# A change to a kernel

A Trainium2 kernel in Tile. Each change is traced through the code before it is run; then its result is given, and at the end why.

## The inputs

From the reference program:

~~~python
kernel_name = 'mk_recurrent_d2_jaxref_r4_4890a3'
~~~

The reference program's inputs, by name, type and shape:

~~~text
L0_attn_x: float32 [4, 1024, 512]
L0_attn_Wqkv: float32 [512, 1536]
L0_attn_bqkv: float32 [1536]
L0_attn_Wout: float32 [512, 512]
L0_attn_bout: float32 [512]
L0_attn_slopes: float32 [16]
L0_ffn_w_fc: float32 [2048, 512]
L0_ffn_w_proj: float32 [512, 2048]
L1_attn_wq: float32 [512, 512]
L1_attn_wk: float32 [512, 512]
L1_attn_wv: float32 [512, 512]
L1_attn_wo: float32 [512, 512]
L1_ffn_wq_gate: int32 [1408, 512]
L1_ffn_s_gate: float32 [1408]
L1_ffn_wq_up: int32 [1408, 512]
L1_ffn_s_up: float32 [1408]
L1_ffn_wq_down: int32 [512, 1408]
L1_ffn_s_down: float32 [512]
~~~

## The kernel

This version passes the check below. Parts that the changes do not touch are left out, as marked.

~~~python
# ... lines 1 to 4 stand in the diff
import concourse.tile as tile
from concourse import mybir
from concourse.masks import make_identity
# ... lines 8 to 13 stand in the diff
P = 128
B, N, D = 4, 1024, 512
NT = B * N
H, HD = 16, 32
KD = D // P
NTILE = NT // P
BLK = 512
TPB = BLK // P
NBLK = NT // BLK
FF0 = 2048
FF1 = 1408
NH1 = FF1 // P
QB = 128.0
QEPS = 1e-6
@with_exitstack
def kernel_body(ctx, tc, ins, out):
# ... lines 30 to 46 stand in the diff
    nc.vector.memset(ones, 1.0)
    eps5 = const.tile([P, 1], F32, tag="eps5", name="eps5")
# ... lines 49 to 54 stand in the diff
    def moments(pool, src, dst, name):
        n = src.shape[1] // 512
        bs = pool.tile([P, n, 6], F32, tag=f"bs{n}", name=f"bs_{name}")
        for c in range(n):
            nc.vector.bn_stats(bs[:, c, :], src[:, c * 512 : (c + 1) * 512])
        nc.vector.bn_aggr(dst, bs.rearrange("p c s -> p (c s)"))
    def inv_std(v, eps):
        nc.scalar.activation(v, v, AF.Sqrt, bias=eps)
        nc.vector.reciprocal(v, v)
    def transpose_to(dst, src, name, on_scalar):
        t = tr(f"tr_{name}")
        for k in range(4):
            nc.tensor.transpose(t[:, k, :], src[:, k * P : (k + 1) * P], ident)
        if on_scalar:
            nc.scalar.copy(dst, t)
        else:
            nc.vector.tensor_copy(dst, t)
    with ExitStack() as es:
        wp = es.enter_context(tc.tile_pool(name="a0w", bufs=1, reuse_waits="tile"))
        p2 = es.enter_context(tc.tile_pool(name="a0", bufs=2, reuse_waits="tile"))
        xt = {}
        def load_x(blk):
            for i in range(TPB):
                t = blk * TPB + i
                xt[t] = p2.tile([P, D], F32, tag="x", name=f"x0_{t}", bufs=6)
                nc.sync.dma_start(out=xt[t], in_=x_t[t])
        load_x(0)
        wqkv = []
        for k in range(KD):
            w = wp.tile([P, 3 * D], F32, tag=f"wqkv{k}", name=f"wqkv{k}")
            nc.sync.dma_start(out=w, in_=ins["Wqkv"][k * P : (k + 1) * P, :])
            wqkv.append(w)
        bqk = wp.tile([P, 8], F32, tag="bqk", name="bqk")
        nc.sync.dma_start(out=bqk, in_=ins["bqk"])
        vb = wp.tile([P, D], F32, tag="vb", name="vb")
        nc.sync.dma_start(out=vb, in_=ins["bv"].partition_broadcast(P))
        slb = wp.tile([P, H], F32, tag="slb", name="slb")
        nc.sync.dma_start(out=slb, in_=ins["slopes"].partition_broadcast(P))
        slp = wp.tile([P, 4], F32, tag="slp", name="slp")
        nc.sync.dma_start(out=slp, in_=ins["slopes_p"])
        bdmask = wp.tile([P, P], F32, tag="bdmask", name="bdmask")
        nc.sync.dma_start(out=bdmask, in_=ins["c_bdmask"])
        kj = wp.tile([P, 1], F32, tag="kj", name="kj")
        nc.sync.dma_start(out=kj, in_=ins["c_kj"])
        boutb = wp.tile([P, D], F32, tag="boutb", name="boutb")
        nc.sync.dma_start(out=boutb, in_=ins["bout"].partition_broadcast(P))
        wout = wp.tile([P, KD, D], F32, tag="wout", name="wout")
        nc.sync.dma_start(out=wout, in_=ins["Wout"].rearrange("(k p) n -> p k n", p=P))
        dec = wp.tile([P, H, P], F32, tag="dec", name="dec")
        qdec = wp.tile([P, 4, P], F32, tag="qdec", name="qdec")
        kdec = wp.tile([P, H], F32, tag="kdec", name="kdec")
        blkdec = wp.tile([P, 4], F32, tag="blkdec", name="blkdec")
        with tc.tile_pool(name="decw", bufs=1) as dp:
            cst = dp.tile([P, 3, P], F32, tag="cst", name="cst")
            nc.sync.dma_start(out=cst, in_=ins["c_decay"])
            nc.vector.tensor_scalar(slb, slb, -1.0, None, ALU.mult)
            nc.vector.tensor_scalar(slp, slp, -1.0, None, ALU.mult)
            for h in range(H):
                nc.scalar.activation(dec[:, h, :], cst[:, 0, :], AF.Exp, scale=slb[:, h : h + 1])
            nc.vector.tensor_tensor(
                dec, dec, cst[:, 1, None, :].to_broadcast([P, H, P]), ALU.mult
            )
            for g in range(4):
                nc.scalar.activation(qdec[:, g, :], cst[:, 2, :], AF.Exp, scale=slp[:, g : g + 1])
            nc.scalar.activation(kdec, slb, AF.Exp, scale=kj)
            nc.scalar.activation(blkdec, slp, AF.Exp, scale=float(P))
        state = [wp.tile([P, TPB + 1, P], F32, tag=f"st{g}", name=f"state{g}") for g in range(4)]
        def prep(blk):
            st = st0[blk]
            xnT = p2.tile([P, KD, BLK], F32, tag="xnT", name=f"xnT0_{blk}")
            for i in range(TPB):
                t = blk * TPB + i
                moments(p2, xt[t], st[:, i, 0:2], f"a{t}")
            inv_std(st[:, :, 1], eps5)
            for i in range(TPB):
                t = blk * TPB + i
                xn = p2.tile([P, D], F32, tag="xn", name=f"xn0_{t}")
                nc.vector.tensor_scalar(
                    xn, xt.pop(t), st[:, i, 0:1], st[:, i, 1:2], ALU.subtract, ALU.mult
                )
                moments(p2, xn, st[:, i, 2:4], f"b{t}")
                transpose_to(xnT[:, :, i * P : (i + 1) * P], xn, f"x0_{t}", True)
            inv_std(st[:, :, 3], eps6)
            return xnT
        def values(blk, xnT):
            v = p2.tile([P, TPB, D], F32, tag="v", name=f"v0_{blk}", bufs=1)
            for i in range(TPB):
                a = acc(f"v0ps_{blk}_{i}")
                for k in range(KD):
                    nc.tensor.matmul(
                        a, lhsT=xnT[:, k, i * P : (i + 1) * P], rhs=wqkv[k][:, 2 * D : 3 * D],
                        start=(k == 0), stop=(k == KD - 1),
                    )
                nc.vector.tensor_tensor(v[:, i, :], a, vb, ALU.add)
            return v
        def project(blk, g, xnT, v):
            nm = f"{blk}_{g}"
            qT = p2.tile([P, BLK], F32, tag="qT", name=f"qT0_{nm}")
            kT = p2.tile([P, BLK], F32, tag="kT", name=f"kT0_{nm}")
            for which, dst in ((1, kT), (0, qT)):
                a = acc(f"qk0_{nm}_{which}")
                c0 = which * D + g * P
                for k in range(KD):
                    nc.tensor.matmul(
                        a, lhsT=wqkv[k][:, c0 : c0 + P], rhs=xnT[:, k, :],
                        start=(k == 0), stop=(k == KD - 1),
                    )
                b0 = which * 4 + g
                nc.scalar.activation(dst, a, AF.Identity, bias=bqk[:, b0 : b0 + 1])
            qd = p2.tile([P, TPB, P], F32, tag="qd", name=f"qd0_{nm}")
            nc.gpsimd.tensor_tensor(
                qd, qT.rearrange("p (c i) -> p c i", i=P),
                qdec[:, g, None, :].to_broadcast([P, TPB, P]), ALU.mult,
            )
            kps = tr(f"k0t_{nm}")
            for i in range(TPB):
                nc.tensor.transpose(kps[:, i, :], kT[:, i * P : (i + 1) * P], ident)
            kd = p2.tile([P, TPB, P], F32, tag="kd", name=f"kd0_{nm}")
            nc.vector.tensor_tensor(
                kd.rearrange("p c (r d) -> p c r d", d=HD),
                kps.rearrange("p c (r d) -> p c r d", d=HD),
                kdec[:, None, 4 * g : 4 * g + 4, None].to_broadcast([P, TPB, 4, HD]),
                ALU.mult,
            )
            u = acc(f"u0_{nm}")
            for i in range(TPB):
# ... lines 181 to 186 left out
            if not fresh:
                nc.gpsimd.tensor_copy(s[:, 0, :], s[:, TPB, :])
            nc.vector.tensor_tensor(
                s[:, 1:, :], u.rearrange("p (c e) -> p c e", e=P),
                bdmask[:, None, :].to_broadcast([P, TPB, P]), ALU.mult,
            )
            for i in range(1 if fresh else 0, TPB):
                nc.vector.scalar_tensor_tensor(
                    s[:, i + 1, :], s[:, i, :], blkdec[:, g : g + 1], s[:, i + 1, :],
                    ALU.mult, ALU.add,
                )
            return qT, kT, qd
        def attend(blk, g, v, qT, kT, qd):
            nm = f"{blk}_{g}"
            fresh = blk % 2 == 0
            pts = []
            for pair in range(2):
                sc = big(f"sc0_{nm}_{pair}")
                for rr in range(2):
                    r0 = (2 * pair + rr) * HD
                    for i in range(TPB):
                        nc.tensor.matmul(
                            sc[:, rr, i * P : (i + 1) * P],
                            lhsT=kT[r0 : r0 + HD, i * P : (i + 1) * P],
                            rhs=qT[r0 : r0 + HD, i * P : (i + 1) * P],
                            start=True, stop=True,
                        )
                pt = p2.tile([P, 2, TPB, P], F32, tag="pt", name=f"pt0_{nm}_{pair}", bufs=3)
                h0 = 4 * g + 2 * pair
                for rr in range(2):
                    nc.vector.tensor_tensor(
                        pt[:, rr], sc[:, rr].rearrange("p (c i) -> p c i", i=P),
                        dec[:, h0 + rr, None, :].to_broadcast([P, TPB, P]), ALU.mult,
                    )
                pts.append(pt)
            o = acc(f"o0_{nm}")
            for i in range(TPB):
                cols = slice(i * P, (i + 1) * P)
                first = fresh and i == 0
                if not first:
                    nc.tensor.matmul(
                        o[:, cols], lhsT=state[g][:, i, :], rhs=qd[:, i, :], start=True, stop=False
                    )
                for r in range(4):
                    h = 4 * g + r
                    nc.tensor.matmul(
                        o[r * HD : (r + 1) * HD, cols],
                        lhsT=v[:, i, h * HD : (h + 1) * HD], rhs=pts[r // 2][:, r % 2, i, :],
                        start=first, stop=True,
                    )
            oT = p2.tile([P, BLK], F32, tag="oT", name=f"oT0_{nm}", bufs=5)
            nc.scalar.copy(oT, o)
            return oT
        def output(blk, oTs):
            for i in range(TPB):
                a = acc(f"wo0_{blk}_{i}")
# ... lines 243 to 247 left out
                nc.vector.tensor_tensor(xs[blk * TPB + i], a, boutb, ALU.add)
        xnT = prep(0)
        for blk in range(NBLK):
            if blk + 1 < NBLK:
                load_x(blk + 1)
            v = values(blk, xnT)
            nxt = project(blk, 0, xnT, v)
            oTs = []
            xnT_next = None
            for g in range(4):
                cur = nxt
                if g < 3:
                    nxt = project(blk, g + 1, xnT, v)
                elif blk + 1 < NBLK:
                    xnT_next = prep(blk + 1)
                oTs.append(attend(blk, g, v, *cur))
            output(blk, oTs)
            xnT = xnT_next
    with ExitStack() as es:
        wp = es.enter_context(tc.tile_pool(name="f0w", bufs=1, reuse_waits="tile"))
        p2 = es.enter_context(tc.tile_pool(name="f0", bufs=2, reuse_waits="tile"))
        nfc, npj = KD, FF0 // P
        wfc = [wp.tile([P, FF0], F32, tag=f"wfc{k}", name=f"wfc{k}") for k in range(nfc)]
        wpj = [wp.tile([P, 4, D], F32, tag=f"wpj{k}", name=f"wpj{k}") for k in range(npj // 4)]
# ... lines 272 to 278 left out
        def ternarize(tiles, name):
            part = wp.tile([P, 4], F32, tag=f"part_{name}", name=f"part_{name}")
            for k, w in enumerate(tiles):
                nc.vector.tensor_reduce(
                    part[:, k : k + 1], w, AX.X, ALU.add, apply_absolute_value=True
                )
            tot = acc(f"tot_{name}")
            nc.tensor.matmul(tot[:, :4], lhsT=ones, rhs=part, start=True, stop=True)
            gam = wp.tile([P, 4], F32, tag=f"gam_{name}", name=f"gam_{name}")
            nc.vector.tensor_reduce(gam[:, 0:1], tot[:, :4], AX.X, ALU.add)
            nc.vector.tensor_scalar(gam[:, 0:1], gam[:, 0:1], 1.0 / (FF0 * D), None, ALU.mult)
            nc.vector.tensor_scalar(gam[:, 1:2], gam[:, 0:1], QEPS, 0.5, ALU.add, ALU.mult)
            nc.vector.tensor_scalar(gam[:, 2:3], gam[:, 1:2], -1.0, None, ALU.mult)
            nc.vector.tensor_scalar(gam[:, 3:4], gam[:, 0:1], 1.0 / QB, None, ALU.mult)
            for k, w in enumerate(tiles):
                neg = p2.tile([P, FF0], F32, tag="h", name=f"neg_{name}_{k}", bufs=3)
                nc.vector.tensor_scalar(neg, w, gam[:, 2:3], None, ALU.is_lt)
                nc.vector.scalar_tensor_tensor(w, w, gam[:, 1:2], neg, ALU.is_gt, ALU.subtract)
            return gam[:, 3:4]
        def quantize(xv, gam):
            nc.vector.tensor_reduce(gam[:, 0:1], xv, AX.X, ALU.max, apply_absolute_value=True)
            nc.vector.reciprocal(gam[:, 1:2], gam[:, 0:1])
            nc.vector.tensor_scalar(xv, xv, gam[:, 1:2], QB, ALU.mult, ALU.mult)
            nc.vector.tensor_scalar(xv, xv, QB - QEPS, -QB + QEPS, ALU.min, ALU.max)
        x0 = {}
        def load_x0(t):
            x0[t] = p2.tile([P, D], F32, tag="x", name=f"x0f_{t}", bufs=3)
            nc.sync.dma_start(out=x0[t], in_=x_t[t])
        load_x0(0)
        g_fc = ternarize(wfc, "fc")
        g_pj = ternarize([w.rearrange("p c n -> p (c n)") for w in wpj], "pj")
        def norm_in(t):
            st = st0[t // TPB]
            i = t % TPB
            xq = p2.tile([P, D], F32, tag="xq", name=f"xq_{t}")
            nc.gpsimd.tensor_scalar(
                xq, x0[t], st[:, i, 0:1], st[:, i, 1:2], ALU.subtract, ALU.mult
            )
            nc.vector.tensor_scalar(xq, xq, st[:, i, 2:3], st[:, i, 3:4], ALU.subtract, ALU.mult)
            gam = p2.tile([P, 3], F32, tag="gam1", name=f"gam1_{t}", bufs=3)
            quantize(xq, gam)
            nc.vector.tensor_scalar(gam[:, 2:3], gam[:, 0:1], g_fc, None, ALU.mult)
            xqT = p2.tile([P, KD, P], F32, tag="xqT", name=f"xqT_{t}")
            transpose_to(xqT, xq, f"xq_{t}", True)
            return xqT, gam[:, 2:3]
        def fc(t, xqT, sc):
            h = p2.tile([P, FF0], F32, tag="h", name=f"h_{t}", bufs=3)
            for half in range(2):
                a = big(f"fc_{t}_{half}")
                for c in range(2):
                    c0 = (2 * half + c) * 512
                    for k in range(KD):
                        nc.tensor.matmul(
                            a[:, c, :], lhsT=xqT[:, k, :], rhs=wfc[k][:, c0 : c0 + 512],
                            start=(k == 0), stop=(k == KD - 1),
                        )
                nc.scalar.activation(
                    h[:, half * 1024 : (half + 1) * 1024], a.rearrange("p c n -> p (c n)"),
                    AF.Gelu, scale=sc,
                )
            mv = p2.tile([P, 2], F32, tag="mv", name=f"mv_{t}", bufs=3)
            moments(p2, h, mv, f"h{t}")
            inv_std(mv[:, 1:2], eps6)
            nc.vector.tensor_scalar(h, h, mv[:, 0:1], mv[:, 1:2], ALU.subtract, ALU.mult)
            gam = p2.tile([P, 3], F32, tag="gam2", name=f"gam2_{t}", bufs=3)
            quantize(h, gam)
            nc.vector.tensor_scalar(gam[:, 2:3], gam[:, 0:1], g_pj, 0.5, ALU.mult, ALU.mult)
            return h, gam[:, 2:3]
        def proj(t, h, hsc):
            def hT_of(q):
                hT = p2.tile([P, 4, P], F32, tag="hT", name=f"hT0_{t}_{q}", bufs=4)
                transpose_to(hT, h[:, q * 512 : (q + 1) * 512], f"h_{t}_{q}", q % 2 == 0)
                return hT
            d = acc(f"pj_{t}")
            hT = hT_of(0)
            for q in range(4):
                nxt = hT_of(q + 1) if q < 3 else None
                for c in range(4):
                    nc.tensor.matmul(
                        d, lhsT=hT[:, c, :], rhs=wpj[q][:, c, :],
                        start=(q == 0 and c == 0), stop=(q == 3 and c == 3),
                    )
                hT = nxt
            th = p2.tile([P, D], F32, tag="th", name=f"th0_{t}")
            nc.scalar.activation(th, d, AF.Tanh, scale=hsc)
# ... lines 364 to 369 stand in the diff
            if t + 1 < NTILE:
                load_x0(t + 1)
            hq = fc(t, *cur)
            if t + 1 < NTILE:
                cur = norm_in(t + 1)
            if pending is not None:
# ... lines 376 to 386 stand in the diff
            nc.sync.dma_start(out=W[n], in_=ins[n + "T"].rearrange("(k p) n -> p k n", p=P))
        rot = wp.tile([P, P], F32, tag="rot", name="rot")
# ... lines 389 to 469 stand in the diff
                        a, lhsT=yT[g, qh][:, c0 : c0 + P], rhs=W["wo"][:, g, :],
# ... lines 471 to 526 stand in the diff
        nc.sync.dma_start(out=sg, in_=ins["s_gate"])
        su = wp.tile([P, NH1], F32, tag="su", name="su")
        nc.sync.dma_start(out=su, in_=ins["s_up"])
        sdb = wp.tile([P, D], F32, tag="sdb", name="sdb")
        nc.sync.dma_start(out=sdb, in_=ins["s_down"].partition_broadcast(P))
        sg2 = wp.tile([P, NH1], F32, tag="sg2", name="sg2")
        nc.vector.tensor_scalar(sg2, sg, 0.5, None, ALU.mult)
        sgu = wp.tile([P, NH1], F32, tag="sgu", name="sgu")
        nc.vector.tensor_tensor(sgu, sg2, su, ALU.mult)
        wg, wu, wd = [], [], []
        for c in range(NH1):
            for n, lst in (("gate", wg), ("up", wu)):
                q = p2.tile([P, KD, P], I32, tag="wint", name=f"{n}_int{c}", bufs=4)
                nc.sync.dma_start(
                    out=q,
                    in_=ins[f"wq_{n}T"][:, c * P : (c + 1) * P].rearrange("(k p) n -> p k n", p=P),
                )
                w = wp.tile([P, KD, P], F32, tag=f"w{n}{c}", name=f"w{n}{c}")
                nc.vector.tensor_scalar(w, q, -128.0, None, ALU.add)
                lst.append(w)
        for c in range(NH1):
            q = p2.tile([P, D], I32, tag="wint", name=f"down_int{c}", bufs=4)
            nc.sync.dma_start(out=q, in_=ins["wq_downT"][c * P : (c + 1) * P, :])
# ... lines 550 to 563 stand in the diff
        def gated(blk, xnT):
            hs = []
            for c in range(NH1):
                gu = big(f"gu_{blk}_{c}")
                for n, w in enumerate((wg, wu)):
                    for k in range(KD):
                        nc.tensor.matmul(
                            gu[:, n, :], lhsT=w[c][:, k, :], rhs=xnT[:, k, :],
                            start=(k == 0), stop=(k == KD - 1),
                        )
                h = p2.tile([P, BLK], F32, tag="h", name=f"h1_{blk}_{c}", bufs=14)
                nc.scalar.activation(h, gu[:, 0, :], AF.Tanh, scale=sg2[:, c : c + 1])
                nc.vector.scalar_tensor_tensor(h, h, 1.0, gu[:, 0, :], ALU.add, ALU.mult)
                nc.vector.scalar_tensor_tensor(
                    h, h, sgu[:, c : c + 1], gu[:, 1, :], ALU.mult, ALU.mult
                )
                hs.append(h)
            return hs
        def down(blk, hs):
            for i in range(TPB):
                t = blk * TPB + i
                s = p2.tile([P, D], F32, tag="s", name=f"s1_{t}")
                nc.sync.dma_start(out=s, in_=s1_t[t])
                d = acc(f"dn_{t}")
                for c in range(NH1):
                    nc.tensor.matmul(
                        d, lhsT=hs[c][:, i * P : (i + 1) * P], rhs=wd[c],
                        start=(c == 0), stop=(c == NH1 - 1),
                    )
                th = p2.tile([P, D], F32, tag="th", name=f"th1_{t}")
# ... lines 594 to 600 stand in the diff
            hs = gated(blk, xnT)
            if blk + 1 < NBLK:
                xnT = prep2(blk + 1)
            down(blk, hs)
def _constants():
    f32 = np.float32
    j = np.arange(P)
    diff = j[None, :] - j[:, None]
    decay = np.stack([np.maximum(diff, 0), diff >= 0, np.broadcast_to(j, (P, P))], 1).astype(f32)
    bdmask = (j[:, None] // HD == j[None, :] // HD).astype(f32)
    kj = (P - j).astype(f32)[:, None]
    half, quarter = HD // 2, HD // 4
    rot = np.zeros((P, P), f32)
    inv = (f32(1.0) / f32(10000.0) ** (np.arange(0, HD, 2, dtype=f32) / f32(HD))).astype(f32)
    ang = np.arange(N, dtype=f32)[:, None] * inv[None, :]
    rope = np.zeros((P, 2, N), f32)
    for f in range(P):
        i = f % HD
        if i >= half:
            rope[f, 0] = 1.0
            continue
        low = i < quarter
        rot[f + quarter if low else f - quarter, f] = 1.0
        rope[f, 0] = np.cos(ang[:, i])
        rope[f, 1] = -np.sin(ang[:, i]) if low else np.sin(ang[:, i])
    return {"c_decay": decay, "c_bdmask": bdmask, "c_kj": kj, "c_rot": rot, "c_rope": rope}
def kernel(
    L0_attn_x, L0_attn_Wqkv, L0_attn_bqkv, L0_attn_Wout, L0_attn_bout, L0_attn_slopes,
    L0_ffn_w_fc, L0_ffn_w_proj, L1_attn_wq, L1_attn_wk, L1_attn_wv, L1_attn_wo,
    L1_ffn_wq_gate, L1_ffn_s_gate, L1_ffn_wq_up, L1_ffn_s_up, L1_ffn_wq_down, L1_ffn_s_down,
):
    import concourse.bacc as bacc
    from concourse.bass_utils import run_bass_kernel_spmd
    a = np.asarray
    bqkv = a(L0_attn_bqkv)
    given = {
        "x": a(L0_attn_x).reshape(NT, D),
        "Wqkv": a(L0_attn_Wqkv),
        "bqk": bqkv[: 2 * D].reshape(8, P).T,
        "bv": bqkv[2 * D :],
        "Wout": a(L0_attn_Wout),
        "bout": a(L0_attn_bout),
        "slopes": a(L0_attn_slopes),
        "slopes_p": np.repeat(a(L0_attn_slopes), HD).reshape(4, P).T,
        "w_fcT": a(L0_ffn_w_fc).T,
        "w_projT": a(L0_ffn_w_proj).T,
        "wqT": a(L1_attn_wq).T,
        "wkT": a(L1_attn_wk).T,
        "wvT": a(L1_attn_wv).T,
        "woT": a(L1_attn_wo).T,
        "wq_gateT": a(L1_ffn_wq_gate).T,
        "wq_upT": a(L1_ffn_wq_up).T,
        "wq_downT": a(L1_ffn_wq_down).T,
        "s_gate": a(L1_ffn_s_gate).reshape(NH1, P).T,
        "s_up": a(L1_ffn_s_up).reshape(NH1, P).T,
        "s_down": a(L1_ffn_s_down),
        **_constants(),
    }
    nc = bacc.Bacc("TRN2", target_bir_lowering=False, num_devices=1)
    arrays, ins = {}, {}
    for name, v in given.items():
        v = np.ascontiguousarray(v)
        arrays[f"in_{name}"] = v
        ins[name] = nc.dram_tensor(
            f"in_{name}", v.shape, mybir.dt.from_np(v.dtype), kind="ExternalInput"
        ).ap()
    out = nc.dram_tensor("out", (NT, D), F32, kind="ExternalOutput").ap()
    with tile.TileContext(nc) as tc:
        kernel_body(tc, ins, out)
    r = run_bass_kernel_spmd(nc, [arrays], core_ids=[0])
    return r.results[0]["out"].reshape(B, N, D)
~~~

## The check

Each version is built for the chip and then run in the instruction-level simulator with its race detector on. The run must end, and the outputs must be finite and agree with the reference within bounds. A version can fail by a data race, a semaphore race, a deadlock, NaN or inf, wrong values, a read of memory that it has not written, or a refusal by the build. The simulator fills memory that was never written with NaN and refuses most reads of bytes that still belong to an earlier tile. Tile gives a tile its slot at its first write; tiles of one tag take their slots in the order in which the code first writes them, while other ready work may be reordered; a deadlock over slots is found when the kernel is built.

## Change 1, to the kernel above

~~~diff
--- before.py
+++ after.py
@@ -1,4 +1,5 @@
 import math
+from collections import deque
 from contextlib import ExitStack
 import numpy as np
 import concourse.bass as bass
@@ -8,6 +9,7 @@
 from concourse._compat import with_exitstack
 F32 = mybir.dt.float32
 I32 = mybir.dt.int32
+BF16 = mybir.dt.bfloat16
 AF = mybir.ActivationFunctionType
 ALU = mybir.AluOpType
 AX = mybir.AxisListType
@@ -30,17 +32,18 @@
     nc = tc.nc
     PSUM = bass.MemoryType.PSUM
     const = ctx.enter_context(tc.tile_pool(name="const", bufs=1))
-    xs_pool = ctx.enter_context(tc.tile_pool(name="xs", bufs=1))
-    psum = ctx.enter_context(tc.tile_pool(name="psum", bufs=2, space=PSUM))
     dram = ctx.enter_context(tc.tile_pool(name="dram", bufs=1, space=bass.MemoryType.DRAM))
     x_t = ins["x"].rearrange("(t p) d -> t p d", p=P)
     out_t = out.rearrange("(t p) d -> t p d", p=P)
+    psum = None
     def big(name):
         return psum.tile([P, 2, 512], F32, tag="big", name=name)
     def acc(name):
         return psum.tile([P, 512], F32, tag="acc", name=name)
     def tr(name):
         return psum.tile([P, 4, P], F32, tag="tr", name=name)
+    x1 = dram.tile([NT, D], F32, tag="x1", name="x1")
+    x1_t = x1.rearrange("(t p) d -> t p d", p=P)
     ident = const.tile([P, P], F32, tag="ident", name="ident")
     make_identity(nc, ident)
     ones = const.tile([P, P], F32, tag="ones", name="ones")
@@ -49,6 +52,11 @@
     nc.vector.memset(eps5, 1e-5)
     eps6 = const.tile([P, 1], F32, tag="eps6", name="eps6")
     nc.vector.memset(eps6, 1e-6)
+    layer0 = ctx.enter_context(ExitStack())
+    psum = layer0.enter_context(
+        tc.tile_pool(name="psum0", bufs=2, space=PSUM, reuse_waits="tile")
+    )
+    xs_pool = layer0.enter_context(tc.tile_pool(name="xs", bufs=1, reuse_waits="tile"))
     xs = [xs_pool.tile([P, D], F32, tag=f"xs{t}", name=f"xs{t}") for t in range(NTILE)]
     st0 = [const.tile([P, TPB, 4], F32, tag=f"st0_{i}", name=f"st0_{i}") for i in range(NBLK)]
     st1 = [const.tile([P, TPB, 2], F32, tag=f"st1_{i}", name=f"st1_{i}") for i in range(NBLK)]
@@ -364,6 +372,7 @@
             nc.vector.scalar_tensor_tensor(th, th, 1.0, d, ALU.add, ALU.mult)
             nc.vector.scalar_tensor_tensor(xs[t], th, hsc, xs[t], ALU.mult, ALU.mult)
             nc.gpsimd.tensor_tensor(xs[t], xs[t], x0.pop(t), ALU.add)
+            nc.sync.dma_start(out=x1_t[t], in_=xs[t])
         cur = norm_in(0)
         pending = None
         for t in range(NTILE):
@@ -376,11 +385,17 @@
                 proj(t - 1, *pending)
             pending = hq
         proj(NTILE - 1, *pending)
+    layer0.close()
     s1 = dram.tile([NT, D], F32, tag="s1", name="s1")
     s1_t = s1.rearrange("(t p) d -> t p d", p=P)
     with ExitStack() as es:
+        pp = es.enter_context(
+            tc.tile_pool(name="psuma", bufs=1, space=PSUM, reuse_waits="tile")
+        )
         wp = es.enter_context(tc.tile_pool(name="a1w", bufs=1, reuse_waits="tile"))
         p2 = es.enter_context(tc.tile_pool(name="a1", bufs=2, reuse_waits="tile"))
+        def ring(name):
+            return pp.tile([P, 2, 512], F32, tag="ring", name=name, bufs=3)
         W = {}
         for n in ("wv", "wk", "wq", "wo"):
             W[n] = wp.tile([P, KD, D], F32, tag=n, name=n)
@@ -389,81 +404,91 @@
         nc.sync.dma_start(out=rot, in_=ins["c_rot"])
         cs = wp.tile([P, 2, N], F32, tag="cs", name="cs")
         nc.sync.dma_start(out=cs, in_=ins["c_rope"])
+        onesb = wp.tile([P, P], BF16, tag="onesb", name="onesb")
+        nc.vector.tensor_copy(onesb, ones)
+        identb = wp.tile([P, P], BF16, tag="identb", name="identb")
+        nc.vector.tensor_copy(identb, ident)
+        pieces = []
+        for i in range(2):
+            m3 = wp.tile([P, TPB, P], BF16, tag=f"m3_{i}", name=f"m3_{i}")
+            nc.vector.memset(m3, 0.0)
+            pieces.append(m3)
         TB = N // P
         QKS = 1.0 / math.sqrt(HD)
+        xnTs = {}
         def prep1(b):
             xnT = p2.tile([P, KD, N], F32, tag="xnT", name=f"xnT1_{b}", bufs=1)
+            xnTs[b] = xnT
             for half in range(2):
                 st = st1[2 * b + half]
+                xt = []
                 for i in range(TPB):
                     t = b * TB + half * TPB + i
-                    moments(p2, xs[t], st[:, i, :], f"c{t}")
+                    x = p2.tile([P, D], F32, tag="x", name=f"x1_{t}", bufs=5)
+                    nc.sync.dma_start(out=x, in_=x1_t[t])
+                    moments(p2, x, st[:, i, :], f"c{t}")
+                    xt.append(x)
                 inv_std(st[:, :, 1], eps5)
                 for i in range(TPB):
                     j = half * TPB + i
                     t = b * TB + j
                     xn = p2.tile([P, D], F32, tag="xn", name=f"xn1_{t}")
                     nc.vector.tensor_scalar(
-                        xn, xs[t], st[:, i, 0:1], st[:, i, 1:2], ALU.subtract, ALU.mult
-                    )
-                    transpose_to(xnT[:, :, j * P : (j + 1) * P], xn, f"x1_{t}", i % 2 == 0)
-            return xnT
-        def heads_in(b, g, xnT):
+                        xn, xt[i], st[:, i, 0:1], st[:, i, 1:2], ALU.subtract, ALU.mult
+                    )
+                    tp = ring(f"tr_x1_{t}")[:, 0, :].rearrange("p (k c) -> p k c", c=P)
+                    for k in range(KD):
+                        nc.tensor.transpose(tp[:, k, :], xn[:, k * P : (k + 1) * P], ident)
+                    dst = xnT[:, :, j * P : (j + 1) * P]
+                    if i % 2 == 0:
+                        nc.scalar.copy(dst, tp)
+                    else:
+                        nc.vector.tensor_copy(dst, tp)
+                    yield
+        heads = {}
+        def heads_in(b, g):
             nm = f"{b}_{g}"
+            xnT = xnTs[b]
             v = p2.tile([P, TB, P], F32, tag="v", name=f"v1_{nm}")
+            kT = p2.tile([P, N], F32, tag="wkT", name=f"wkT1_{nm}")
+            qT = p2.tile([P, N], F32, tag="wqT", name=f"wqT1_{nm}")
+            heads[b, g] = v, kT, qT
+            for n, dst in (("wk", kT), ("wq", qT)):
+                for half in range(2):
+                    cols = slice(half * 512, (half + 1) * 512)
+                    a = ring(f"{n}1_{nm}_{half}")
+                    for k in range(KD):
+                        nc.tensor.matmul(
+                            a[:, 0, :], lhsT=W[n][:, k, g * P : (g + 1) * P], rhs=xnT[:, k, cols],
+                            start=(k == 0), stop=(k == KD - 1),
+                        )
+                    raw = p2.tile([P, 512], F32, tag="raw", name=f"raw_{n}_{nm}_{half}")
+                    nc.scalar.copy(raw, a[:, 0, :])
+                    yield
+                    ro = ring(f"rot_{n}_{nm}_{half}")[:, 0, :]
+                    nc.tensor.matmul(ro, lhsT=rot, rhs=raw, start=True, stop=True)
+                    nc.vector.tensor_tensor(dst[:, cols], ro, cs[:, 1, cols], ALU.mult)
+                    nc.vector.tensor_tensor(raw, raw, cs[:, 0, cols], ALU.mult)
+                    nc.vector.tensor_tensor(dst[:, cols], dst[:, cols], raw, ALU.add)
+            yield
             for half in range(2):
-                a = acc(f"v1ps_{nm}_{half}")
+                a = ring(f"v1ps_{nm}_{half}")
                 for i in range(TPB):
                     t0 = (half * TPB + i) * P
                     for k in range(KD):
                         nc.tensor.matmul(
-                            a[:, i * P : (i + 1) * P], lhsT=xnT[:, k, t0 : t0 + P],
+                            a[:, 0, i * P : (i + 1) * P], lhsT=xnT[:, k, t0 : t0 + P],
                             rhs=W["wv"][:, k, g * P : (g + 1) * P],
                             start=(k == 0), stop=(k == KD - 1),
                         )
                 nc.vector.tensor_copy(
-                    v[:, half * TPB : (half + 1) * TPB, :], a.rearrange("p (c e) -> p c e", e=P)
-                )
-            outs = []
-            for n in ("wk", "wq"):
-                dst = p2.tile([P, N], F32, tag=n + "T", name=f"{n}T1_{nm}")
-                for half in range(2):
-                    cols = slice(half * 512, (half + 1) * 512)
-                    a = acc(f"{n}1_{nm}_{half}")
-                    for k in range(KD):
-                        nc.tensor.matmul(
-                            a, lhsT=W[n][:, k, g * P : (g + 1) * P], rhs=xnT[:, k, cols],
-                            start=(k == 0), stop=(k == KD - 1),
-                        )
-                    raw = p2.tile([P, 512], F32, tag="raw", name=f"raw_{n}_{nm}_{half}")
-                    nc.scalar.copy(raw, a)
-                    ro = tr(f"rot_{n}_{nm}_{half}").rearrange("p a b -> p (a b)")
-                    nc.tensor.matmul(ro, lhsT=rot, rhs=raw, start=True, stop=True)
-                    nc.vector.tensor_tensor(dst[:, cols], ro, cs[:, 1, cols], ALU.mult)
-                    nc.gpsimd.tensor_tensor(raw, raw, cs[:, 0, cols], ALU.mult)
-                    nc.gpsimd.tensor_tensor(dst[:, cols], dst[:, cols], raw, ALU.add)
-                outs.append(dst)
-            return v, outs[0], outs[1]
-        def scores(nm, r, qt, kT, qT):
-            r0 = r * HD
-            sc = big(f"sc1_{nm}")
-            for n in range(2):
-                nc.tensor.matmul(
-                    sc[:, n, :], lhsT=qT[r0 : r0 + HD, qt * P : (qt + 1) * P],
-                    rhs=kT[r0 : r0 + HD, n * 512 : (n + 1) * 512], start=True, stop=True,
-                )
-            scf = sc.rearrange("p a b -> p (a b)")
-            m = p2.tile([P, 4], F32, tag="m", name=f"m_{nm}", bufs=4)
-            nc.vector.tensor_reduce(m[:, 0:1], scf, AX.X, ALU.max)
-            nc.vector.tensor_scalar(m[:, 1:2], m[:, 0:1], -QKS, None, ALU.mult)
-            p = p2.tile([P, N], F32, tag="p", name=f"p_{nm}")
-            nc.scalar.activation(p, scf, AF.Exp, bias=m[:, 1:2], scale=QKS, accum_out=m[:, 2:3])
-            nc.vector.reciprocal(m[:, 3:4], m[:, 2:3])
-            nc.vector.tensor_scalar(p, p, m[:, 3:4], None, ALU.mult)
-            return p
+                    v[:, half * TPB : (half + 1) * TPB, :],
+                    a[:, 0, :].rearrange("p (c e) -> p c e", e=P),
+                )
+                yield
         def wo_out(b, yT):
             for i in range(TB):
-                a = acc(f"wo1_{b}_{i}")
+                a = ring(f"wo1_{b}_{i}")[:, 0, :]
                 qh, c0 = i // 4, (i % 4) * P
                 for g in range(4):
                     nc.tensor.matmul(
@@ -471,56 +496,161 @@
                         start=(g == 0), stop=(g == 3),
                     )
                 so = p2.tile([P, D], F32, tag="so", name=f"so_{b}_{i}")
-                nc.vector.tensor_copy(so, a)
+                nc.scalar.copy(so, a)
                 nc.sync.dma_start(out=s1_t[b * TB + i], in_=so)
-        for b in range(B):
-            xnT = prep1(b)
-            nxt = heads_in(b, 0, xnT)
-            yT = {}
-            for g in range(4):
-                v, kT, qT = nxt
-                units = [(qh, r, qt) for qh in range(2) for r in range(4) for qt in range(4)]
-                queue = []
-                hold = {}
-                def finish(unit, p):
-                    qh, r, qt = unit
-                    nm = f"{b}_{g}_{qh}_{r}_{qt}"
-                    if qt % 2 == 0:
-                        hold["pT"] = p2.tile([P, TB, 2 * P], F32, tag="pT", name=f"pT_{nm}")
-                    pT = hold["pT"]
-                    c0 = (qt % 2) * P
-                    for half in range(2):
-                        transpose_to(
-                            pT[:, half * 4 : half * 4 + 4, c0 : c0 + P],
-                            p[:, half * 512 : (half + 1) * 512], f"p_{nm}_{half}", half == 0,
-                        )
-                    if qt % 2 == 0:
-                        return
-                    if r == 0 and qt == 1:
-                        hold["y"] = acc(f"y_{nm}")
-                    y = hold["y"]
-                    q0 = (qt // 2) * 2 * P
-                    for kb in range(TB):
-                        nc.tensor.matmul(
-                            y[r * HD : (r + 1) * HD, q0 : q0 + 2 * P],
-                            lhsT=v[:, kb, r * HD : (r + 1) * HD], rhs=pT[:, kb, :],
-                            start=(kb == 0), stop=(kb == TB - 1),
-                        )
-                    if r == 3 and qt == 3:
-                        yT[g, qh] = p2.tile([P, 512], F32, tag=f"yT{g}{qh}", name=f"yT_{nm}", bufs=1)
-                        nc.scalar.copy(yT[g, qh], y)
-                for n, unit in enumerate(units):
-                    qh, r, qt = unit
-                    p = scores(f"{b}_{g}_{qh}_{r}_{qt}", r, qh * 4 + qt, kT, qT)
-                    queue.append((unit, p))
-                    if len(queue) > 1:
-                        finish(*queue.pop(0))
-                    if n == 16 and g < 3:
-                        nxt = heads_in(b, g + 1, xnT)
-                while queue:
-                    finish(*queue.pop(0))
-            wo_out(b, yT)
+                yield
+        filler = deque()
+        def fill(n):
+            while n and filler:
+                if next(filler[0], filler) is filler:
+                    filler.popleft()
+                else:
+                    n -= 1
+        def finish(gen):
+            while gen in filler:
+                fill(1)
+        def top(u, j, hp, mx):
+            b, g, qh = u
+            _, kT, qT = heads[b, g]
+            qt, n = j // 2, j % 2
+            sc = ring(f"sq_{b}_{g}_{qh}_{j}_{hp}")
+            q0 = qh * 512 + qt * P
+            for hh in range(2):
+                r = slice((2 * hp + hh) * HD, (2 * hp + hh + 1) * HD)
+                nc.tensor.matmul(
+                    sc[:, hh, :], lhsT=qT[r, q0 : q0 + P], rhs=kT[r, n * 512 : (n + 1) * 512],
+                    start=True, stop=True,
+                )
+            nc.vector.tensor_reduce(mx[:, qt, 2 * hp : 2 * hp + 2, n], sc, AX.X, ALU.max)
+        def split(s, u, mx):
+            nm = p2.tile([P, TPB, 4], F32, tag="nm", name=f"nm_{s}")
+            nc.vector.tensor_reduce(nm, mx, AX.X, ALU.max, negate=True)
+            m3 = pieces[s % 2].rearrange("p q (h c) -> p q h c", c=HD)
+            nc.vector.tensor_copy(m3[:, :, :, 0], nm)
+            nc.vector.tensor_tensor(nm, nm, m3[:, :, :, 0], ALU.subtract)
+            nc.vector.tensor_copy(m3[:, :, :, 1], nm)
+            nc.vector.tensor_tensor(nm, nm, m3[:, :, :, 1], ALU.subtract)
+            nc.vector.tensor_copy(m3[:, :, :, 2], nm)
+        def turn(s):
+            tp = pp.tile([P, TPB, P], BF16, tag="ring", name=f"tr_m_{s}", bufs=3)
+            for i in range(TPB):
+                nc.tensor.transpose(tp[:, i, :], pieces[s % 2][:, i, :], identb)
+            mT = p2.tile([P, TPB * P], BF16, tag="mT", name=f"mT_{s}")
+            nc.scalar.copy(mT, tp.rearrange("p q c -> p (q c)"))
+            return mT
+        def expo(u, kb, hp, mT, pT):
+            b, g, qh = u
+            _, kT, qT = heads[b, g]
+            sc = ring(f"sk_{b}_{g}_{qh}_{kb}_{hp}")
+            rows = [(2 * hp + hh) * HD for hh in range(2)]
+            for hh, r0 in enumerate(rows):
+                nc.tensor.matmul(
+                    sc[:, hh, :], lhsT=kT[r0 : r0 + HD, kb * P : (kb + 1) * P],
+                    rhs=qT[r0 : r0 + HD, qh * 512 : (qh + 1) * 512], start=True, stop=False,
+                )
+            for hh, r0 in enumerate(rows):
+                nc.tensor.matmul(
+                    sc[:, hh, :], lhsT=onesb[r0 : r0 + 3, :], rhs=mT[r0 : r0 + 3, :],
+                    start=False, stop=True,
+                )
+            nc.scalar.activation(pT[:, 2 * hp : 2 * hp + 2, :], sc, AF.Exp, scale=QKS)
+        def values1(u, kb, pT, y):
+            v = heads[u[0], u[1]][0]
+            for h in range(4):
+                r = slice(h * HD, (h + 1) * HD)
+                nc.tensor.matmul(
+                    y[r, :], lhsT=v[:, kb, r], rhs=pT[:, h, :],
+                    start=(kb == 0), stop=(kb == TB - 1),
+                )
+        def sums(z, parts):
+            for n, part in enumerate(parts):
+                for h in range(4):
+                    nc.tensor.matmul(
+                        z[h * HD : (h + 1) * HD, :], lhsT=ones[:, :HD], rhs=part[:, h, :],
+                        start=(n == 0), stop=(n == len(parts) - 1),
+                    )
+        units = [(b, g, qh) for b in range(B) for g in range(4) for qh in range(2)]
+        yTs = {b: {} for b in range(B)}
+        filler.append(prep1(0))
+        filler.append(heads_in(0, 0))
+        fill(1000)
+        mT = None
+        late = None
+        fed = None
+        for s in range(len(units) + 1):
+            new = units[s] if s < len(units) else None
+            old = units[s - 1] if s else None
+            if new and new[2] == 0:
+                if fed is not None:
+                    finish(fed)
+                n = s // 2 + 1
+                if n < 4 * B:
+                    b, g = divmod(n, 4)
+                    if g == 0:
+                        filler.append(prep1(b))
+                    fed = heads_in(b, g)
+                    filler.append(fed)
+            mx = p2.tile([P, TPB, 4, 2], F32, tag="mx", name=f"mx_{s}") if new else None
+            y = pp.tile([P, 512], F32, tag="y", name=f"y_{s}") if old else None
+            held, parts = None, []
+            for j in range(TB + 1):
+                if j < TB:
+                    pT = None
+                    if old:
+                        pT = p2.tile([P, 4, 512], F32, tag="pT", name=f"pT_{s}_{j}", bufs=4)
+                    for hp in range(2):
+                        if new:
+                            top(new, j, hp, mx)
+                        if old:
+                            expo(old, j, 1 - hp, mT, pT)
+                if old and j:
+                    values1(old, j - 1, held, y)
+                if j == TB and new:
+                    split(s, new, mx)
+                if old and j < TB:
+                    if j % 4 == 1:
+                        part = p2.tile([P, 4, 512], F32, tag="part", name=f"part_{s}_{j}", bufs=3)
+                        nc.gpsimd.tensor_tensor(part, held, pT, ALU.add)
+                        parts.append(part)
+                    elif j % 4:
+                        nc.gpsimd.tensor_tensor(parts[-1], parts[-1], pT, ALU.add)
+                    held = pT
+                if late and j == 3:
+                    u, yr, ps = late
+                    z = pp.tile([P, 512], F32, tag="z", name=f"z_{s}")
+                    sums(z, ps)
+                    rz = p2.tile([P, 512], F32, tag="rz", name=f"rz_{s}")
+                    nc.vector.reciprocal(rz, z)
+                    b, g, qh = u
+                    yT = p2.tile([P, 512], F32, tag=f"yT{g}{qh}", name=f"yT_{b}_{g}_{qh}", bufs=1)
+                    nc.vector.tensor_tensor(yT, yr, rz, ALU.mult)
+                    yTs[b][g, qh] = yT
+                    if g == 3 and qh == 1:
+                        filler.appendleft(wo_out(b, yTs[b]))
+                    late = None
+                if j in (0, 2, 4, 5, 7, 8):
+                    fill(2)
+            if old:
+                yr = p2.tile([P, 512], F32, tag="yr", name=f"yr_{s}")
+                nc.scalar.copy(yr, y)
+                late = old, yr, parts
+            if new:
+                mT = turn(s)
+        u, yr, ps = late
+        z = pp.tile([P, 512], F32, tag="z", name="z_last")
+        sums(z, ps)
+        rz = p2.tile([P, 512], F32, tag="rz", name="rz_last")
+        nc.vector.reciprocal(rz, z)
+        b, g, qh = u
+        yT = p2.tile([P, 512], F32, tag=f"yT{g}{qh}", name=f"yT_{b}_{g}_{qh}", bufs=1)
+        nc.vector.tensor_tensor(yT, yr, rz, ALU.mult)
+        yTs[b][g, qh] = yT
+        filler.append(wo_out(b, yTs[b]))
+        fill(1000)
     with ExitStack() as es:
+        psum = es.enter_context(
+            tc.tile_pool(name="psum1", bufs=2, space=PSUM, reuse_waits="tile")
+        )
         wp = es.enter_context(tc.tile_pool(name="f1w", bufs=1, reuse_waits="tile"))
         p2 = es.enter_context(tc.tile_pool(name="f1", bufs=2, reuse_waits="tile"))
         sg = wp.tile([P, NH1], F32, tag="sg", name="sg")
@@ -550,14 +680,19 @@
             w = wp.tile([P, D], F32, tag=f"wd{c}", name=f"wd{c}")
             nc.vector.scalar_tensor_tensor(w, q, -128.0, sdb, ALU.add, ALU.mult)
             wd.append(w)
+        x2 = {}
         def prep2(blk):
             st = st1[blk]
+            for i in range(TPB):
+                t = blk * TPB + i
+                x2[t] = p2.tile([P, D], F32, tag="x", name=f"x2_{t}", bufs=8)
+                nc.sync.dma_start(out=x2[t], in_=x1_t[t])
             xnT = p2.tile([P, KD, BLK], F32, tag="xnT", name=f"xnT2_{blk}")
             for i in range(TPB):
                 t = blk * TPB + i
                 xn = p2.tile([P, D], F32, tag="xn", name=f"xn2_{t}")
                 nc.gpsimd.tensor_scalar(
-                    xn, xs[t], st[:, i, 0:1], st[:, i, 1:2], ALU.subtract, ALU.mult
+                    xn, x2[t], st[:, i, 0:1], st[:, i, 1:2], ALU.subtract, ALU.mult
                 )
                 transpose_to(xnT[:, :, i * P : (i + 1) * P], xn, f"x2_{t}", True)
             return xnT
@@ -594,7 +729,7 @@
                 nc.scalar.activation(th, d, AF.Tanh, scale=0.5)
                 nc.vector.scalar_tensor_tensor(th, th, 1.0, d, ALU.add, ALU.mult)
                 nc.vector.scalar_tensor_tensor(th, th, 0.5, s, ALU.mult, ALU.mult)
-                nc.gpsimd.tensor_tensor(th, th, xs[t], ALU.add)
+                nc.gpsimd.tensor_tensor(th, th, x2.pop(t), ALU.add)
                 nc.sync.dma_start(out=out_t[t], in_=th)
         xnT = prep2(0)
         for blk in range(NBLK):
~~~

### Trace

1. Hunks in order.
   - Imports: adds `deque` and `BF16`.
   - Setup: `psum` becomes late-bound. DRAM tile `x1` [4096,512] is added. `layer0` holds `psum0` (big 2×2, acc 2, tr 2 = 8 banks) and `xs`.
   - Layer-0 FFN: `proj` stores `xs[t]` to `x1_t[t]`, then `layer0.close()`.
   - Layer-1 attention: pool `psuma` has `ring` (3 slots of 2 banks), `y` and `z`. It adds `onesb`, `identb` and two `pieces` tiles. `prep1`, `heads_in` and `wo_out` become generators run through `filler`. Scores are computed twice (`top`, `expo`), and the row maximum enters as three bf16 pieces.
   - Layer-1 FFN: pool `psum1`; `prep2` reloads `x2` from `x1_t`, tag "x", 8 slots.

2. Does anything read `xs` or `psum` after they close? `prep1` and `prep2` now load from `x1_t`, and `down` adds `x2.pop(t)`. `big`, `acc` and `tr` read the enclosing `psum`, rebound to `psum1` before layer-1 FFN use. Attention uses only `pp`. `x1` is written by `nc.sync.dma_start(out=x1_t[t], in_=xs[t])` for every t before any load of it. This closes.

3. PSUM in attention: ring 3×2 banks, `y` 1, `z` 1, total 8. SBUF per partition: weights, tables and constants in `a1w` are about 44,000 B. `a1` holds xnT 16384, x 10240, xn 4096, v/wkT/wqT 24576, raw 4096, so 4096, pT 32768, part 24576, rz 4096, yr 4096, the eight yT 16384, mT 2048 and some small tiles, about 148,000 B. With `const` the sum is about 194,000 B against the roughly 208 KiB the Trainium skill gives, more than 5 KiB clear.

4. Do the accumulation flags in `expo` hold? `sc[:, 0, :]` and `sc[:, 1, :]` are separate 2 KiB banks. Each gets a `start=True` matmul from row group r0, then a `start=False` one from the same r0 with K=3. The second start clears only its own bank, and no bank sees two row groups within a tile. The Trainium skill's PSUM page limits the clear to the bank and the quadrants written, so the four quadrant groups in `y` and `z` are independent as well.

5. Do the three pieces reach the right rows? `m3[:, :, :, c]` is column h*32+c; after the transpose it is partition h*32+c, and `mT[r0 : r0 + 3, :]` reads hi, mid and lo. The other columns were zeroed by `nc.vector.memset(m3, 0.0)`. The transpose has bf16 input and bf16 output with unit step and even runs. `negate=True` is taken as negating the result; the Trainium skill does not say.

6. `part` has 3 slots. Unit s writes parts at j=1 and j=5. `sums` at j=3 of the next unit frees both, after that unit took the third slot at j=1. `pT` has 4 slots: pT_j reuses pT_{j-4}, whose readers were issued by iteration j-3. Both hold.

7. `yT` has one slot per tag. For batch 0, `wo_out` is put at the left of `filler` at s=9, j=3. Fills at j=4,5,7,8 give 8 yields, which are its 8 tiles. The next `yT00` is written at s=10, j=3, after those reads. This closes.

8. `wkT` and `wqT` have the default two slots. Which tiles live together? `units` runs (b,g,qh), and `old = units[s - 1]`. At s=2, `new` is (0,1,0) and `old` is (0,0,1). `top` reads `heads[0,1]`; `expo(old, j, ...)` reads `kT` of `heads[0,0]` for j=0..7. So kT_0 and kT_1 hold both slots throughout s=2.

9. When is kT_2 first written? At s=2, `new[2] == 0`, `finish(fed)` leaves `heads_in(0,1)` done, n=2, and `heads_in(0, 2)` is appended. Fills run at j=0, so `heads_in(0,2)` starts in the same s. Can Tile simply delay its writes until kT_0 is released? That depends on what the delayed instructions hold.

10. Run `fill(2)` at s=2, j=0. First step: ring tile `wk1_0_2_0`, copied to raw_0, released. Second step: ring tile `rot_wk_0_2_0` gets its matmul; its reader `nc.vector.tensor_tensor(dst[:, cols], ro, cs[:, 1, cols], ALU.mult)` is the first write of kT_2 and has no slot. The ring slot stays held, and raw_0 stays held, since the final add into `dst` reads it. The same step issues `wk1_0_2_1`, copied to raw_1, the second and last `raw` slot.

11. At j=1, `top` and `expo` still have two ring slots and proceed. At j=2, after `top` and `expo`, `fill(2)` issues `rot_wk_0_2_1`, whose reader also writes kT_2: a second ring slot is held, and raw_1 with it. Then `wq1_0_2_0` takes the third ring slot. Its reader `nc.scalar.copy(raw, a[:, 0, :])` needs a third `raw` tile, and both `raw` slots wait on kT_2. All three ring slots are now held.

12. Can reordering break it? Ring tiles are first written in code order, so the ring tiles of `expo(old, 3, ...)` through `expo(old, 7, ...)` come after these three. kT_0 is released only after `expo(old, 7, ...)`. The chain is: kT_2 needs kT_0's slot, which needs `expo` at j=3..7, which needs a ring slot, which needs readers that write kT_2 or wait for `raw`. The cycle is closed. Holding back the rotation matmul changes nothing, as later ring tiles may not pass it.

13. Was the earlier trip free of this? At s=0 `old` is None, and `heads_in(0,1)` takes the second, empty slot, so s=2 is the first encounter. The old code called `heads_in(b, g + 1, xnT)` at n=16 of group g, when group g-1 was wholly finished, so two slots sufficed there.

14. Weighing: data paths, bank use, space and accumulation flags close. The slot cycle at s=2 over `wkT`, `raw` and `ring` arises on every order that Tile's rule allows, and should be found when the kernel is built. The forecast is a deadlock, with a builder refusal over an unseen operand rule as the lesser risk.

Verdict before the run: it deadlocks (chance of passing: 5 in 100).

### Result

The version deadlocked.

~~~text
DeadlockException: Deadlock detected!
Tile xn1_10_9016 (needed by I-9017, InstTensorScalarPtr from kernel.py::436) is waiting for a slot of tag 'xn' of pool 'a1' (bufs=2); all of that tag's slots are held by xn1_8_8947, xn1_9_8955.
Tile x1_15_9111 (needed by I-9112, InstDMACopy from kernel.py::428) is waiting for a slot of tag 'x' of pool 'a1' (bufs=5); all of that tag's slots are held by x1_10_8935, x1_11_8940, x1_12_9096, x1_13_9101, x1_14_9106.
Tile wkT1_0_2_7795 (needed by I-7806, InstTensorTensor from kernel.py::470) is waiting for a slot of tag 'wkT' of pool 'a1' (bufs=2); all of that tag's slots are held by wkT1_0_0_7293, wkT1_0_1_7389.
Tile raw_wq_0_2_0_7879 (needed by I-7880, InstTensorCopy from kernel.py::466) is waiting for a slot of tag 'raw' of pool 'a1' (bufs=2); all of that tag's slots are held by raw_wk_0_2_0_7802, raw_wk_0_2_1_7814.
If the tiles on a line above must be live at the same time, raise bufs= for their tag or give some of them another tag.
  line 803, in kernel: with tile.TileContext(nc) as tc:
~~~

## Trying a fix

Steps 8 to 12 found this: `wkT1_0_2` waits on `wkT1_0_0` and `wkT1_0_1`, and `raw_wq_0_2_0` on both `raw` slots; `xn1_10` and `x1_15` queue behind. Three head groups overlap, so `wkT`, `wqT` and likewise `v` each need a third slot.

~~~diff
--- before.py
+++ after.py
@@ -450,7 +450,7 @@
             nm = f"{b}_{g}"
             xnT = xnTs[b]
-            v = p2.tile([P, TB, P], F32, tag="v", name=f"v1_{nm}")
-            kT = p2.tile([P, N], F32, tag="wkT", name=f"wkT1_{nm}")
-            qT = p2.tile([P, N], F32, tag="wqT", name=f"wqT1_{nm}")
+            v = p2.tile([P, TB, P], F32, tag="v", name=f"v1_{nm}", bufs=3)
+            kT = p2.tile([P, N], F32, tag="wkT", name=f"wkT1_{nm}", bufs=3)
+            qT = p2.tile([P, N], F32, tag="wqT", name=f"wqT1_{nm}", bufs=3)
             heads[b, g] = v, kT, qT
             for n, dst in (("wk", kT), ("wq", qT)):
~~~

Group n is last read at s=2n+2, and group n+3 is first written at s=2n+4 or later, so three slots close the cycle. The cost is 3 x 4096 = 12288 B, taking about 194,000 B to about 206,200 B of about 208 KiB. The `xn` and `x` waits should vanish, since their transposes only lacked ring slots. What remains is an operand refusal or a value error that the build-time deadlock hid. Chance of passing: 85 in 100.

The patched version passed the check.

The run confirms the cure: the build orders every tile, and the values agree; the patched version was not run on a chip. It gives up 12,288 B per partition and keeps the whole change and its overlap. The try says that `wqT` and `v` each need a third slot; this was not tested singly and is not proven. Their group lifetimes overlap in the same way, but by the printed code at s=2, if only one of these two tags kept two slots, its blocked readers would hold only two of the three `ring` slots.

## Why change 1 failed

The rule is Tile's: tiles of one tag are first written in the order of the code, so a later `ring` tile cannot take a slot before an earlier one, and finds none once tiles with blocked readers hold all three. A tag then needs as many slots as it has groups alive, if the release of the oldest group depends on a later tile of that shared ring and the blocked tiles fill the ring. Before the change, `heads_in(b, g + 1, xnT)` was called inside group g's own loop, when group g-1's `finish` calls had all been issued. Two groups were alive, and two slots were enough.

On a chip. The build stops while the instructions are being ordered, so no program exists and nothing reaches a chip.

The trace in hindsight. Steps 8 to 12 decided it and hold. The message bears out the `wkT` and `raw` waits; that `ring` was full remains inferred, as it lists no such tag. Step 3 recounts to 44,032 B for `a1w` and 147,456 B for the large `a1` tags, and the patched version still fits with three more slots of 4,096 B. The guess in step 5 about `negate=True` is not contradicted by the patched version, which keeps that line. Its right values prove the sign only if the exponential overflows with the other one, because otherwise the same shift enters `y` and `z` and cancels in `nc.vector.tensor_tensor(yT, yr, rz, ALU.mult)`. The trace did not foresee the `xn` and `x` waits, which likely only follow from the stalled ring; they are gone in the patched version.

To carry over. When a change starts producing a later group's tiles while a lagging consumer still reads an earlier group's, count the groups alive at once against each tag's slots. Then check whether the stalled producer can hold every slot of a shared ring that the lagging consumer needs.
